# Order of the second-layer row sums within the vector engine's step of a raw-semaphore CIN + MLP kernel

A Trainium2 kernel in raw Bass, reviewed for correctness before it was run.

## The reference

~~~python
import numpy as np
import jax
import jax.numpy as jnp
def _softmax(x, axis=-1):
    return jax.nn.softmax(x, axis=axis)
def _gelu(x):
    return jax.nn.gelu(x, approximate=True)
def _silu(x):
    return jax.nn.silu(x)
def _sigmoid(x):
    return jax.nn.sigmoid(x)
def _layernorm(x, axis=-1, eps=1e-05):
    m = jnp.mean(x, axis=axis, keepdims=True)
    v = jnp.var(x, axis=axis, keepdims=True)
    return (x - m) / jnp.sqrt(v + eps)
def _scatter_add(tgt, idx, src, axis=0):
    return tgt.at[idx].add(src)
def _segment_sum(src, seg, n):
    return jax.ops.segment_sum(src, seg, n)
kernel_name = 'mk_dlrm_tower_d1_rec_r8_5099cc'
def setup_inputs(seed: int=0):
    np.random.seed(seed)
    _w = jnp.asarray
    def _rec_inputs():
        import jax
        import jax.numpy as jnp
        _tk = jax.random.key(seed)
        dense_ctx = jax.random.normal(jax.random.fold_in(_tk, 190), (1024, 16), jnp.float32)
        ids = jnp.stack([jax.random.randint(jax.random.fold_in(_tk, 200 + f), (1024,), 0, v, jnp.int32) for f, v in enumerate([125000, 125000, 125000, 1250, 1000, 1000, 12500, 12500, 1000, 12500, 1000, 1250, 12500, 1250, 1000, 1250, 1000, 12500, 12500, 12500, 12500, 1250, 1000, 1000, 1250, 1000, 1250, 1000, 1250, 1250, 1000, 1000])], axis=1)
        tbl_0 = 0.05 * jax.random.normal(jax.random.fold_in(_tk, 500 + 0), (125000, 64), jnp.float32)
        tbl_1 = 0.05 * jax.random.normal(jax.random.fold_in(_tk, 500 + 1), (125000, 64), jnp.float32)
        tbl_2 = 0.05 * jax.random.normal(jax.random.fold_in(_tk, 500 + 2), (125000, 64), jnp.float32)
        tbl_3 = 0.05 * jax.random.normal(jax.random.fold_in(_tk, 500 + 3), (1250, 64), jnp.float32)
        tbl_4 = 0.05 * jax.random.normal(jax.random.fold_in(_tk, 500 + 4), (1000, 64), jnp.float32)
        tbl_5 = 0.05 * jax.random.normal(jax.random.fold_in(_tk, 500 + 5), (1000, 64), jnp.float32)
        tbl_6 = 0.05 * jax.random.normal(jax.random.fold_in(_tk, 500 + 6), (12500, 64), jnp.float32)
        tbl_7 = 0.05 * jax.random.normal(jax.random.fold_in(_tk, 500 + 7), (12500, 64), jnp.float32)
        tbl_8 = 0.05 * jax.random.normal(jax.random.fold_in(_tk, 500 + 8), (1000, 64), jnp.float32)
        tbl_9 = 0.05 * jax.random.normal(jax.random.fold_in(_tk, 500 + 9), (12500, 64), jnp.float32)
        tbl_10 = 0.05 * jax.random.normal(jax.random.fold_in(_tk, 500 + 10), (1000, 64), jnp.float32)
        tbl_11 = 0.05 * jax.random.normal(jax.random.fold_in(_tk, 500 + 11), (1250, 64), jnp.float32)
        tbl_12 = 0.05 * jax.random.normal(jax.random.fold_in(_tk, 500 + 12), (12500, 64), jnp.float32)
        tbl_13 = 0.05 * jax.random.normal(jax.random.fold_in(_tk, 500 + 13), (1250, 64), jnp.float32)
        tbl_14 = 0.05 * jax.random.normal(jax.random.fold_in(_tk, 500 + 14), (1000, 64), jnp.float32)
        tbl_15 = 0.05 * jax.random.normal(jax.random.fold_in(_tk, 500 + 15), (1250, 64), jnp.float32)
        tbl_16 = 0.05 * jax.random.normal(jax.random.fold_in(_tk, 500 + 16), (1000, 64), jnp.float32)
        tbl_17 = 0.05 * jax.random.normal(jax.random.fold_in(_tk, 500 + 17), (12500, 64), jnp.float32)
        tbl_18 = 0.05 * jax.random.normal(jax.random.fold_in(_tk, 500 + 18), (12500, 64), jnp.float32)
        tbl_19 = 0.05 * jax.random.normal(jax.random.fold_in(_tk, 500 + 19), (12500, 64), jnp.float32)
        tbl_20 = 0.05 * jax.random.normal(jax.random.fold_in(_tk, 500 + 20), (12500, 64), jnp.float32)
        tbl_21 = 0.05 * jax.random.normal(jax.random.fold_in(_tk, 500 + 21), (1250, 64), jnp.float32)
        tbl_22 = 0.05 * jax.random.normal(jax.random.fold_in(_tk, 500 + 22), (1000, 64), jnp.float32)
        tbl_23 = 0.05 * jax.random.normal(jax.random.fold_in(_tk, 500 + 23), (1000, 64), jnp.float32)
        tbl_24 = 0.05 * jax.random.normal(jax.random.fold_in(_tk, 500 + 24), (1250, 64), jnp.float32)
        tbl_25 = 0.05 * jax.random.normal(jax.random.fold_in(_tk, 500 + 25), (1000, 64), jnp.float32)
        tbl_26 = 0.05 * jax.random.normal(jax.random.fold_in(_tk, 500 + 26), (1250, 64), jnp.float32)
        tbl_27 = 0.05 * jax.random.normal(jax.random.fold_in(_tk, 500 + 27), (1000, 64), jnp.float32)
        tbl_28 = 0.05 * jax.random.normal(jax.random.fold_in(_tk, 500 + 28), (1250, 64), jnp.float32)
        tbl_29 = 0.05 * jax.random.normal(jax.random.fold_in(_tk, 500 + 29), (1250, 64), jnp.float32)
        tbl_30 = 0.05 * jax.random.normal(jax.random.fold_in(_tk, 500 + 30), (1000, 64), jnp.float32)
        tbl_31 = 0.05 * jax.random.normal(jax.random.fold_in(_tk, 500 + 31), (1000, 64), jnp.float32)
        _rk = jax.random.fold_in(_tk, 7)
        W_top1 = 0.0693375 * jax.random.normal(jax.random.fold_in(_tk, 801), (208, 512), jnp.float32)
        W_top2 = 0.0441942 * jax.random.normal(jax.random.fold_in(_tk, 802), (512, 256), jnp.float32)
        W_top3 = 0.0625 * jax.random.normal(jax.random.fold_in(_tk, 803), (256, 1), jnp.float32)
        b_top1 = jnp.zeros((512,), jnp.float32)
        b_top2 = jnp.zeros((256,), jnp.float32)
        return (dense_ctx, ids, tbl_0, tbl_1, tbl_2, tbl_3, tbl_4, tbl_5, tbl_6, tbl_7, tbl_8, tbl_9, tbl_10, tbl_11, tbl_12, tbl_13, tbl_14, tbl_15, tbl_16, tbl_17, tbl_18, tbl_19, tbl_20, tbl_21, tbl_22, tbl_23, tbl_24, tbl_25, tbl_26, tbl_27, tbl_28, tbl_29, tbl_30, tbl_31, W_top1, b_top1, W_top2, b_top2, W_top3)
    dense_ctx, ids, tbl_0, tbl_1, tbl_2, tbl_3, tbl_4, tbl_5, tbl_6, tbl_7, tbl_8, tbl_9, tbl_10, tbl_11, tbl_12, tbl_13, tbl_14, tbl_15, tbl_16, tbl_17, tbl_18, tbl_19, tbl_20, tbl_21, tbl_22, tbl_23, tbl_24, tbl_25, tbl_26, tbl_27, tbl_28, tbl_29, tbl_30, tbl_31, W_top1, b_top1, W_top2, b_top2, W_top3 = _rec_inputs()
    def _L0_rec_setup():
        import jax, jax.numpy as jnp
        import numpy as np
        B, F_SIZE, DIM = (256, 32, 64)
        LAYER_SIZES = (128, 128)
        def _cin_forward(inputs, Ws, bs):
            batch, _, dim = inputs.shape
            x0 = inputs
            h = inputs
            finals = []
            n_layers = len(Ws)
            for i in range(n_layers):
                H = h.shape[1]
                M = x0.shape[1]
                z = jnp.einsum('bhd,bmd->bhmd', h, x0).reshape(batch, H * M, dim)
                out = jnp.einsum('bcd,oc->bod', z, Ws[i]) + bs[i][None, :, None]
                out = jax.nn.relu(out)
                size = Ws[i].shape[0]
                if i != n_layers - 1:
                    h = out[:, :size // 2, :]
                    finals.append(out[:, size // 2:, :])
                else:
                    finals.append(out)
            result = jnp.concatenate(finals, axis=1)
            return jnp.sum(result, axis=-1)
        key = jax.random.key(seed)
        k1, k2, k3 = jax.random.split(key, 3)
        inputs = jax.random.normal(k1, (B, F_SIZE, DIM), dtype=jnp.float32)
        W0 = jax.random.normal(k2, (128, F_SIZE * F_SIZE), dtype=jnp.float32) * 0.03
        b0 = jnp.zeros((128,), dtype=jnp.float32)
        W1 = jax.random.normal(k3, (128, 64 * F_SIZE), dtype=jnp.float32) * 0.03
        b1 = jnp.zeros((128,), dtype=jnp.float32)
        return {'inputs': inputs, 'W0': W0, 'b0': b0, 'W1': W1, 'b1': b1}
    _L0_rec_all = _L0_rec_setup()
    _L0_rec_in = {k: v for k, v in _L0_rec_all.items() if k in ('W0', 'b0', 'W1', 'b1')}
    del _L0_rec_all
    return {'dense_ctx': dense_ctx, 'ids': ids, 'tbl_0': tbl_0, 'tbl_1': tbl_1, 'tbl_2': tbl_2, 'tbl_3': tbl_3, 'tbl_4': tbl_4, 'tbl_5': tbl_5, 'tbl_6': tbl_6, 'tbl_7': tbl_7, 'tbl_8': tbl_8, 'tbl_9': tbl_9, 'tbl_10': tbl_10, 'tbl_11': tbl_11, 'tbl_12': tbl_12, 'tbl_13': tbl_13, 'tbl_14': tbl_14, 'tbl_15': tbl_15, 'tbl_16': tbl_16, 'tbl_17': tbl_17, 'tbl_18': tbl_18, 'tbl_19': tbl_19, 'tbl_20': tbl_20, 'tbl_21': tbl_21, 'tbl_22': tbl_22, 'tbl_23': tbl_23, 'tbl_24': tbl_24, 'tbl_25': tbl_25, 'tbl_26': tbl_26, 'tbl_27': tbl_27, 'tbl_28': tbl_28, 'tbl_29': tbl_29, 'tbl_30': tbl_30, 'tbl_31': tbl_31, 'W_top1': W_top1, 'b_top1': b_top1, 'W_top2': W_top2, 'b_top2': b_top2, 'W_top3': W_top3, 'L0_rec_W0': _L0_rec_in['W0'], 'L0_rec_b0': _L0_rec_in['b0'], 'L0_rec_W1': _L0_rec_in['W1'], 'L0_rec_b1': _L0_rec_in['b1']}
def reference(dense_ctx, ids, tbl_0, tbl_1, tbl_2, tbl_3, tbl_4, tbl_5, tbl_6, tbl_7, tbl_8, tbl_9, tbl_10, tbl_11, tbl_12, tbl_13, tbl_14, tbl_15, tbl_16, tbl_17, tbl_18, tbl_19, tbl_20, tbl_21, tbl_22, tbl_23, tbl_24, tbl_25, tbl_26, tbl_27, tbl_28, tbl_29, tbl_30, tbl_31, W_top1, b_top1, W_top2, b_top2, W_top3, L0_rec_W0, L0_rec_b0, L0_rec_W1, L0_rec_b1):
    import jax
    import jax.numpy as jnp
    def _L0_rec_ref(inputs, W0, b0, W1, b1):
        import jax, jax.numpy as jnp
        import numpy as np
        B, F_SIZE, DIM = (256, 32, 64)
        LAYER_SIZES = (128, 128)
        def _cin_forward(inputs, Ws, bs):
            batch, _, dim = inputs.shape
            x0 = inputs
            h = inputs
            finals = []
            n_layers = len(Ws)
            for i in range(n_layers):
                H = h.shape[1]
                M = x0.shape[1]
                z = jnp.einsum('bhd,bmd->bhmd', h, x0).reshape(batch, H * M, dim)
                out = jnp.einsum('bcd,oc->bod', z, Ws[i]) + bs[i][None, :, None]
                out = jax.nn.relu(out)
                size = Ws[i].shape[0]
                if i != n_layers - 1:
                    h = out[:, :size // 2, :]
                    finals.append(out[:, size // 2:, :])
                else:
                    finals.append(out)
            result = jnp.concatenate(finals, axis=1)
            return jnp.sum(result, axis=-1)
        return _cin_forward(inputs, (W0, W1), (b0, b1))
    e = jnp.stack([tbl_0[ids[:, 0]], tbl_1[ids[:, 1]], tbl_2[ids[:, 2]], tbl_3[ids[:, 3]], tbl_4[ids[:, 4]], tbl_5[ids[:, 5]], tbl_6[ids[:, 6]], tbl_7[ids[:, 7]], tbl_8[ids[:, 8]], tbl_9[ids[:, 9]], tbl_10[ids[:, 10]], tbl_11[ids[:, 11]], tbl_12[ids[:, 12]], tbl_13[ids[:, 13]], tbl_14[ids[:, 14]], tbl_15[ids[:, 15]], tbl_16[ids[:, 16]], tbl_17[ids[:, 17]], tbl_18[ids[:, 18]], tbl_19[ids[:, 19]], tbl_20[ids[:, 20]], tbl_21[ids[:, 21]], tbl_22[ids[:, 22]], tbl_23[ids[:, 23]], tbl_24[ids[:, 24]], tbl_25[ids[:, 25]], tbl_26[ids[:, 26]], tbl_27[ids[:, 27]], tbl_28[ids[:, 28]], tbl_29[ids[:, 29]], tbl_30[ids[:, 30]], tbl_31[ids[:, 31]]], axis=1)
    z = _L0_rec_ref(e, L0_rec_W0, L0_rec_b0, L0_rec_W1, L0_rec_b1)
    z = z.reshape(z.shape[0], -1)
    h = jnp.concatenate([z, dense_ctx], axis=1)
    h = jnp.maximum(h @ W_top1 + b_top1, 0.0)
    h = jnp.maximum(h @ W_top2 + b_top2, 0.0)
    y = h @ W_top3
    return y
_drawn_inputs = setup_inputs
def setup_inputs(seed=0):
    import zlib
    import numpy as np
    out = dict(_drawn_inputs(seed))
    spreads = {'b_top1': (0.0, 2.0),
     'b_top2': (0.0, 2.0),
     'L0_rec_b0': (0.0, 0.1),
     'L0_rec_b1': (0.0, 0.568)}
    factors = {'tbl_0': 8.0,
     'tbl_1': 8.0,
     'tbl_2': 8.0,
     'tbl_3': 8.0,
     'tbl_4': 8.0,
     'tbl_5': 8.0,
     'tbl_6': 8.0,
     'tbl_7': 8.0,
     'tbl_8': 8.0,
     'tbl_9': 8.0,
     'tbl_10': 8.0,
     'tbl_11': 8.0,
     'tbl_12': 8.0,
     'tbl_13': 8.0,
     'tbl_14': 8.0,
     'tbl_15': 8.0,
     'tbl_16': 8.0,
     'tbl_17': 8.0,
     'tbl_18': 8.0,
     'tbl_19': 8.0,
     'tbl_20': 8.0,
     'tbl_21': 8.0,
     'tbl_22': 8.0,
     'tbl_23': 8.0,
     'tbl_24': 8.0,
     'tbl_25': 8.0,
     'tbl_26': 8.0,
     'tbl_27': 8.0,
     'tbl_28': 8.0,
     'tbl_29': 8.0,
     'tbl_30': 8.0,
     'tbl_31': 8.0,
     'L0_rec_W0': 8.0,
     'L0_rec_W1': 7.693,
     'dense_ctx': 8.0}
    for name, (base, spread) in spreads.items():
        noise = np.random.default_rng([zlib.crc32(name.encode()), seed]).standard_normal(out[name].shape)
        drawn = base * np.exp(spread * noise) if base else spread * noise
        out[name] = jnp.asarray(drawn.astype(out[name].dtype))
    for name, factor in factors.items():
        out[name] = (out[name] * factor).astype(out[name].dtype)
    return out
~~~

## The kernel before

This version passed the check below.

~~~python
import numpy as np
import concourse.bass as bass
from concourse import mybir
from contextlib import ExitStack
F32 = mybir.dt.float32
F32R = mybir.dt.float32r
I32 = mybir.dt.int32
ALU = mybir.AluOpType
ACT = mybir.ActivationFunctionType
AX = mybir.AxisListType
P = 128
BATCH, FIELDS, DIM, DENSE = 1024, 32, 64, 16
OUT = 128
HID = OUT // 2
QUADS = P // FIELDS
QUAD_ORDER = (0, 2, 1, 3)
ROWS = 16
COLS = ROWS * DIM
BLOCKS = BATCH // ROWS
HALVES = 2
SC = COLS // HALVES
SROWS = ROWS // HALVES
STEPS = BLOCKS * HALVES
LAST = STEPS - 1
BODY = 4
ITERS = STEPS // BODY
LEFT = FIELDS // 2
HBLKS = HID // FIELDS
ROTS = FIELDS // QUADS
LOW = ROTS // 2
GATHERS = FIELDS * ROWS // P
GROUP = P // ROWS
AHEAD = 3
WRITTEN = 16 * 2 * GATHERS
PITCH = BATCH * DIM + 1024
H1, H2 = 512, 256
C1, C2 = H1 // P, H2 // P
MN = BATCH // SC
P1, P2, P3, P4 = (0, 0), (0, LOW), (1, LOW), (1, 0)
def tiles(p, a, b):
    first = p[0] * ROTS + p[1]
    return slice(first + a, first + b)
SPLITS = (tiles(P1, 0, 4), tiles(P2, 0, 4), tiles(P3, 0, 2), tiles(P4, 0, 2))
SIZES = (4, 4, 2, 2)
FIRST = (0, 4, 8, 10)
NSPLIT = sum(SIZES)
WHOLE3, WHOLE4 = tiles(P3, 2, 4), tiles(P4, 2, 4)
def cin_mlp(nc, ids, first_row, tables, dense_t, w0_first, w0_second, w0l_first, w0l_second, w1, b0, b1,
            w_top1, b_top1, w_top2, b_top2, w_top3, y):
    ctx = ExitStack()
    with ctx:
        def sb(name, shape, dt=F32):
            return ctx.enter_context(nc.sbuf_tensor(name, shape, dt))
        def pb(name, shape):
            return ctx.enter_context(nc.psum_tensor(name, shape, F32))
        def sem(name):
            return ctx.enter_context(nc.semaphore(name))
        fields_dram = nc.dram_tensor("fields_dram", (2 * FIELDS, PITCH), F32).ap()
        ids_sb = sb("ids_sb", [P, BLOCKS * GATHERS], I32)
        first_row_sb = sb("first_row_sb", [P, GATHERS], I32)
        idx = [sb(f"idx{b}", [P, GATHERS], I32) for b in range(2)]
        emb = [sb(f"emb{b}", [P, GATHERS, DIM]) for b in range(2)]
        rot_low = [sb(f"rot_low{b}", [P, LOW, SC]) for b in range(4)]
        rot_high = [sb(f"rot_high{b}", [P, LOW, SC]) for b in range(2)]
        xrep = sb("xrep", [P, COLS])
        prod = [sb(f"prod{k}", [P, LOW, SC]) for k in range(4)]
        prod4 = sb("prod4", [P, 2, SC])
        zh = [sb(f"zh{u}", [P, SIZES[u], SC], F32R) for u in range(4)]
        zl = [sb(f"zl{u}", [P, SIZES[u], SC], F32R) for u in range(4)]
        left_x = sb("left_x", [P, SC])
        left_y = sb("left_y", [P, SC])
        left_parts = sb("left_parts", [P, SC], F32R)
        relu0 = sb("relu0", [P, SC])
        relu1 = sb("relu1", [P, SC])
        w0_sb = sb("w0_sb", [P, LOW, OUT])
        w0b_sb = sb("w0b_sb", [P, LOW, OUT])
        w0l_sb = sb("w0l_sb", [P, HALVES, OUT])
        w0lb_sb = sb("w0lb_sb", [P, HALVES, OUT])
        w0l_parts = sb("w0l_parts", [P, HALVES, OUT], F32R)
        w1_sb = sb("w1_sb", [P, HBLKS * ROTS, OUT])
        w1h = sb("w1h", [P, NSPLIT, OUT], F32R)
        w1l = sb("w1l", [P, NSPLIT, OUT], F32R)
        b0_sb = sb("b0_sb", [P, 1])
        b1_sb = sb("b1_sb", [P, 1])
        wt1_sb = sb("wt1_sb", [P, 2, H1])
        bt1_sb = sb("bt1_sb", [P, C1])
        wt2_sb = sb("wt2_sb", [P, C1, H2])
        bt2_sb = sb("bt2_sb", [P, C2])
        wt3_sb = sb("wt3_sb", [P, C2])
        sums0 = sb("sums0", [P, BATCH // 2])
        feat0 = sb("feat0", [P, BATCH])
        feat1 = sb("feat1", [P, BATCH])
        h1_sb = prod
        h2_sb = rot_low[:C2]
        y_sb = xrep
        out0 = pb("out0", [P, SC])
        out1 = pb("out1", [P, SC])
        hrep = [pb(f"hrep{j}", [P, SC]) for j in range(HBLKS)]
        xr = pb("xr", [P, SC])
        lz = pb("lz", [P, SC])
        z4 = pb("z4", [P, 2, SC])
        banks = [t[:, :] for t in (out0, out1, hrep[0], hrep[1], xr, lz)] + [z4[:, 0, :], z4[:, 1, :]]
        ids_loaded = sem("ids_loaded")
        idx_made = sem("idx_made")
        gather_started = sem("gather_started")
        gathered = [sem(f"gathered{b}") for b in range(2)]
        scratch_written = [sem(f"scratch_written{b}") for b in range(2)]
        xrep_loaded = sem("xrep_loaded")
        left_x_loaded = sem("left_x_loaded")
        left_y_loaded = sem("left_y_loaded")
        rot_low_loaded = [sem(f"rot_low_loaded{b}") for b in range(4)]
        rot_high_loaded = [sem(f"rot_high_loaded{b}") for b in range(2)]
        w0_loaded = sem("w0_loaded")
        w1_loaded = sem("w1_loaded")
        bias_loaded = sem("bias_loaded")
        top_loaded = sem("top_loaded")
        w0_folded = sem("w0_folded")
        w0l_rounded = sem("w0l_rounded")
        w0l_split = sem("w0l_split")
        w1_rounded = sem("w1_rounded")
        w1_split = sem("w1_split")
        zeroed = sem("zeroed")
        xr_copied = sem("xr_copied")
        x_made = sem("x_made")
        p1_made = sem("p1_made")
        p2_made = sem("p2_made")
        p3_made = sem("p3_made")
        z4_made = sem("z4_made")
        p4_made = sem("p4_made")
        zh_made = [sem(f"zh_made{u}") for u in range(4)]
        zl_made = [sem(f"zl_made{u}") for u in range(4)]
        split_used = [sem(f"split_used{u}") for u in range(4)]
        whole3_used = sem("whole3_used")
        whole4_used = sem("whole4_used")
        l0_done = sem("l0_done")
        hrep0_made = sem("hrep0_made")
        hrep1_made = sem("hrep1_made")
        relu0_made = sem("relu0_made")
        relu1_made = sem("relu1_made")
        sum0_made = sem("sum0_made")
        sum1_made = sem("sum1_made")
        left_copied = sem("left_copied")
        left_made = sem("left_made")
        left_rounded = sem("left_rounded")
        left_split = sem("left_split")
        feat0_made = sem("feat0_made")
        h1_done = sem("h1_done")
        h1_made = sem("h1_made")
        h2_done = sem("h2_done")
        h2_made = sem("h2_made")
        y_done = sem("y_done")
        y_made = sem("y_made")
        y_stored = sem("y_stored")
        block = ctx.enter_context(nc.Block())
        def known(i):
            return isinstance(i, int)
        def is_past(i, c, m):
            return not known(i) or BODY * i + c > m
        def is_up_to(i, c, m):
            return not known(i) or BODY * i + c <= m
        @block.gpsimd
        def _(pool):
            def number_rows(n, b):
                pool.tensor_tensor(idx[b][:, :], ids_sb[:, bass.ds(n * GATHERS, GATHERS)], first_row_sb[:, :],
                                   ALU.add).then_inc(idx_made, 1)
            def gather(b, g):
                pool.indirect_dma_start(
                    out=emb[b][:, g, :], out_offset=None, in_=tables,
                    in_offset=bass.IndirectOffsetOnAxis(ap=idx[b][:, g:g + 1], axis=0),
                ).then_inc(gathered[b], 16)
            def gathers(i, c):
                n, b = i * 2 + c // 2 + AHEAD, (c // 2 + AHEAD) % 2
                if c % 2 == 0:
                    pool.wait_ge(idx_made, n + 1)
                    pool.sem_inc(gather_started, 1)
                for g in range(c % 2 * 2, c % 2 * 2 + 2):
                    gather(b, g)
            def low_part(m, u, product):
                pool.wait_ge(zh_made[u], m + 1)
                if not known(m) or m > 0:
                    pool.wait_ge(split_used[u], m)
                pool.tensor_tensor(zl[u][:, :, :], product[:, 0:SIZES[u], :], zh[u][:, :, :].bitcast(F32),
                                   ALU.subtract).then_inc(zl_made[u], 1)
            def step(i, c):
                m = i * BODY + c
                if is_up_to(i, c, LAST - 2 * AHEAD):
                    gathers(i, c)
                low_part(m, 0, prod[1])
                low_part(m, 1, prod[2])
                low_part(m, 2, prod[3])
                if c % 2 and is_up_to(i, c, LAST - 2 * AHEAD - 2):
                    n, b = i * 2 + c // 2 + AHEAD + 1, (c // 2 + AHEAD + 1) % 2
                    pool.wait_ge(scratch_written[b], (i + (c // 2 + AHEAD + 1) // 2) * WRITTEN)
                    number_rows(n, b)
            pool.wait_ge(ids_loaded, 32)
            for n in range(AHEAD):
                if n >= 2:
                    pool.wait_ge(scratch_written[n % 2], WRITTEN)
                number_rows(n, n % 2)
                pool.wait_ge(idx_made, n + 1)
                for g in range(GATHERS):
                    gather(n % 2, g)
            pool.wait_ge(scratch_written[AHEAD % 2], AHEAD // 2 * WRITTEN)
            number_rows(AHEAD, AHEAD % 2)
            for c in range(BODY):
                step(0, c)
            with pool.Fori(1, ITERS - 2) as i:
                for c in range(BODY):
                    step(i, c)
            for k in (ITERS - 2, ITERS - 1):
                for c in range(BODY):
                    step(k, c)
        @block.sync
        def _(sp):
            def write_scratch(n, b, nth):
                sp.wait_ge(gathered[b], nth * (16 * GATHERS))
                for g in range(GATHERS):
                    for c in range(2):
                        row = c * FIELDS + g * GROUP
                        sp.dma_start(
                            fields_dram[row:row + GROUP, bass.ds(n * COLS, COLS)].rearrange("f (r d) -> r f d", d=DIM),
                            emb[b][:, g, :]).then_inc(scratch_written[b], 16)
            def load_rotations(m, high, tile, loaded):
                for q in QUAD_ORDER:
                    first = high * LOW * QUADS + q
                    rows = fields_dram[first:first + FIELDS, bass.ds(m * SC, SC)]
                    src = bass.AP(tensor=rows.tensor, offset=rows.offset,
                                  ap=[[PITCH, FIELDS], [QUADS * PITCH, LOW], [1, SC]])
                    sp.dma_start(tile[q * FIELDS:(q + 1) * FIELDS, :, :], src).then_inc(loaded, 16)
            def load_low(m, b):
                load_rotations(m, 0, rot_low[b], rot_low_loaded[b])
            def load_high(m, b):
                load_rotations(m, 1, rot_high[b], rot_high_loaded[b])
            def load_xrep(n):
                for q in QUAD_ORDER:
                    sp.dma_start(xrep[q * FIELDS:(q + 1) * FIELDS, :],
                                 fields_dram[0:FIELDS, bass.ds(n * COLS, COLS)]).then_inc(xrep_loaded, 16)
            def load_left(n, tile, row, loaded):
                for q in QUAD_ORDER:
                    sp.dma_start(tile[q * FIELDS:(q + 1) * FIELDS, :],
                                 fields_dram[row:row + LEFT, bass.ds(n * COLS, COLS)].rearrange(
                                     "i (h c) -> i h c", h=HALVES)).then_inc(loaded, 16)
            def step(i, c):
                m = i * BODY + c
                if c % HALVES and is_up_to(i, c, LAST - 4):
                    n, b = i * 2 + (c + 3) // 2, (c + 3) // 2 % 2
                    sp.wait_ge(scratch_written[b], (i + (c + 3) // 4 + 1) * WRITTEN)
                    sp.wait_ge(xr_copied, m + 3)
                    load_xrep(n)
                    sp.wait_ge(left_copied, n)
                    load_left(n, left_x, 0, left_x_loaded)
                    sp.wait_ge(left_made, n)
                    load_left(n, left_y, LEFT, left_y_loaded)
                if is_up_to(i, c, LAST - 2):
                    sp.wait_ge(p3_made, m + 1)
                    load_high(m + 2, c % 2)
                if is_up_to(i, c, LAST - 4):
                    b = (c // 2) % 2
                    if c % 2 == 0:
                        sp.wait_ge(scratch_written[b], (i + (c // 2 + 2) // 2 + 1) * WRITTEN)
                    sp.wait_ge(p4_made, m + 1)
                    load_low(m + 4, c)
                if c % HALVES and is_up_to(i, c, LAST - 6):
                    n, b = i * 2 + c // 2 + AHEAD, (c // 2 + AHEAD) % 2
                    write_scratch(n, b, i + (c // 2 + AHEAD) // 2 + 1)
            sp.dma_start(ids_sb[:, :], ids).then_inc(ids_loaded, 16)
            sp.dma_start(first_row_sb[:, :], first_row).then_inc(ids_loaded, 16)
            write_scratch(0, 0, 1)
            sp.wait_ge(scratch_written[0], WRITTEN)
            load_xrep(0)
            load_low(0, 0)
            load_left(0, left_x, 0, left_x_loaded)
            load_left(0, left_y, LEFT, left_y_loaded)
            load_low(1, 1)
            load_high(0, 0)
            write_scratch(1, 1, 1)
            load_high(1, 1)
            sp.wait_ge(scratch_written[1], WRITTEN)
            sp.wait_ge(xr_copied, 2)
            load_xrep(1)
            sp.wait_ge(left_copied, 1)
            load_left(1, left_x, 0, left_x_loaded)
            sp.wait_ge(left_made, 1)
            load_left(1, left_y, LEFT, left_y_loaded)
            load_low(2, 2)
            load_low(3, 3)
            write_scratch(2, 0, 2)
            for c in range(BODY):
                step(0, c)
            with sp.Fori(1, ITERS - 2) as i:
                for c in range(BODY):
                    step(i, c)
            for k in (ITERS - 2, ITERS - 1):
                for c in range(BODY):
                    step(k, c)
            sp.wait_ge(y_made, MN)
            sp.dma_start(y.rearrange("b o -> o b"), y_sb[0:1, :]).then_inc(y_stored, 16)
            sp.wait_ge(y_stored, 16)
        @block.scalar
        def _(act):
            def copy_x(m, c):
                if c == 0:
                    act.wait_ge(xrep_loaded, (m // 2 + 1) * (16 * QUADS) if known(m) else m * (8 * QUADS) + 16 * QUADS)
                if is_past(m, 0, 0) if not known(m) else m > 0:
                    act.wait_ge(x_made, m)
                act.activation(xr[:, :], xrep[:, c * SC:(c + 1) * SC], ACT.Copy).then_inc(xr_copied, 1)
            def copy_left(n):
                act.wait_ge(left_x_loaded, (n + 1) * (16 * QUADS))
                if not known(n) or n > 0:
                    act.wait_ge(left_split, n)
                act.activation(lz[:, :], left_x[:, :], ACT.Copy).then_inc(left_copied, 1)
            def round_left(n):
                act.wait_ge(left_made, n + 1)
                if not known(n) or n > 0:
                    act.wait_ge(l0_done, n * 2)
                act.activation(left_parts[:, :], lz[:, :], ACT.Copy).then_inc(left_rounded, 1)
            def round_split(m, u, made, product):
                act.wait_ge(made, m + 1)
                if not known(m) or m > 0:
                    act.wait_ge(split_used[u], m)
                act.activation(zh[u][:, :, :], product, ACT.Copy).then_inc(zh_made[u], 1)
            def finish_l1(m):
                act.wait_ge(split_used[3], m + 1)
                if not known(m) or m > 0:
                    act.wait_ge(sum1_made, m)
                act.activation(relu1[:, :], out1[:, :], ACT.Relu, bias=b1_sb[:, :]).then_inc(relu1_made, 1)
            def replicate_h(m, j, made):
                rows = HID if j == 0 else FIELDS
                for c in range(P // rows):
                    to = slice(c * rows, (c + 1) * rows)
                    h = slice(0, HID) if j == 0 else slice((c + j) % HBLKS * FIELDS, ((c + j) % HBLKS + 1) * FIELDS)
                    op = act.activation(hrep[j][to, :], out0[h, :], ACT.Relu, bias=b0_sb[h, :])
                op.then_inc(made, 1)
            def replicate_h0(m):
                act.wait_ge(l0_done, m + 1)
                if not known(m) or m > 0:
                    act.wait_ge(p2_made, m)
                replicate_h(m, 0, hrep0_made)
            def replicate_h1(m):
                if not known(m) or m > 0:
                    act.wait_ge(p4_made, m)
                replicate_h(m, 1, hrep1_made)
            def finish_l0(m, b, pair):
                if b == 0 and (not known(pair) or pair > 0):
                    act.wait_ge(sum0_made, pair)
                act.activation(relu0[b * HID:(b + 1) * HID, :], out0[HID:P, :], ACT.Relu,
                               bias=b0_sb[HID:P, :]).then_inc(relu0_made, 1)
            def step(i, c):
                m = i * BODY + c
                b = c % HALVES
                if is_up_to(i, c, LAST - 2):
                    copy_x(m + 2, b)
                if b == 0 and is_up_to(i, c, LAST - 2):
                    copy_left(i * 2 + (c + 2) // 2)
                if b == 1 and is_up_to(i, c, LAST - 1):
                    round_left(i * 2 + (c + 1) // 2)
                round_split(m, 0, p1_made, prod[1][:, :, :])
                if is_past(i, c, 0):
                    finish_l1(m - 1)
                round_split(m, 1, p2_made, prod[2][:, :, :])
                round_split(m, 2, p3_made, prod[3][:, 0:SIZES[2], :])
                if is_up_to(i, c, LAST - 1):
                    replicate_h0(m + 1)
                    finish_l0(m + 1, 1 - b, i * 2 + (c + 1) // 2)
                round_split(m, 3, z4_made, z4[:, :, :])
                if is_up_to(i, c, LAST - 1):
                    replicate_h1(m + 1)
            act.dma_start(w0_sb[:, :, :], w0_first).then_inc(w0_loaded, 16)
            act.dma_start(w0b_sb[:, :, :], w0_second).then_inc(w0_loaded, 16)
            act.dma_start(w0l_sb[:, :, :], w0l_first).then_inc(w0_loaded, 16)
            act.dma_start(w0lb_sb[:, :, :], w0l_second).then_inc(w0_loaded, 16)
            act.dma_start(b0_sb[:, :], b0).then_inc(bias_loaded, 16)
            act.dma_start(b1_sb[:, :], b1).then_inc(bias_loaded, 16)
            act.dma_start(w1_sb[:, :, :], w1).then_inc(w1_loaded, 16)
            act.wait_ge(w0_folded, 4)
            act.activation(w0l_parts[:, :, :], w0l_sb[:, :, :], ACT.Copy).then_inc(w0l_rounded, 1)
            act.wait_ge(w1_loaded, 16)
            for u in range(4):
                act.activation(w1h[:, FIRST[u]:FIRST[u] + SIZES[u], :], w1_sb[:, SPLITS[u], :],
                               ACT.Copy).then_inc(w1_rounded, 1)
            act.wait_ge(bias_loaded, 32)
            copy_x(0, 0)
            copy_left(0)
            copy_x(1, 1)
            round_left(0)
            replicate_h0(0)
            finish_l0(0, 0, 0)
            replicate_h1(0)
            for c in range(BODY):
                step(0, c)
            act.wait_ge(zeroed, 1)
            act.dma_start(feat0[0:DENSE, :], dense_t).then_inc(top_loaded, 16)
            act.dma_start(wt1_sb[:, :, :], w_top1).then_inc(top_loaded, 16)
            act.dma_start(bt1_sb[:, :], b_top1).then_inc(top_loaded, 16)
            act.dma_start(wt2_sb[:, :, :], w_top2).then_inc(top_loaded, 16)
            act.dma_start(bt2_sb[:, :], b_top2).then_inc(top_loaded, 16)
            act.dma_start(wt3_sb[:, :], w_top3).then_inc(top_loaded, 16)
            with act.Fori(1, ITERS - 1) as i:
                for c in range(BODY):
                    step(i, c)
            for c in range(BODY):
                step(ITERS - 1, c)
            act.wait_ge(sum0_made, BLOCKS)
            to = feat0[HID:P, :].rearrange("p (m b r) -> p b m r", b=HALVES, r=SROWS)
            for b in range(HALVES):
                act.activation(to[:, b], sums0[b * HID:(b + 1) * HID, :].rearrange("p (m r) -> p m r", r=SROWS),
                               ACT.Copy).then_inc(feat0_made, 1)
            finish_l1(LAST)
            act.wait_ge(top_loaded, 96)
            for j in range(C1 * MN):
                c, half = j // MN, j % MN
                act.wait_ge(h1_done, j + 1)
                act.activation(h1_sb[c][:, half, :], banks[j], ACT.Relu, bias=bt1_sb[:, c:c + 1]).then_inc(h1_made, 1)
            for j in range(C2 * MN):
                c, half = j // MN, j % MN
                act.wait_ge(h2_done, j + 1)
                act.activation(h2_sb[c][:, half, :], banks[j], ACT.Relu, bias=bt2_sb[:, c:c + 1]).then_inc(h2_made, 1)
            for half in range(MN):
                act.wait_ge(y_done, half + 1)
                act.activation(y_sb[0:1, half * SC:(half + 1) * SC], banks[C2 * MN + half][0:1, :],
                               ACT.Copy).then_inc(y_made, 1)
        @block.vector
        def _(dve):
            def repeated(ap, times):
                return ap[:, :].unsqueeze(1).broadcast_to([P, times, SC])
            def products_l0(m, c, nth):
                dve.wait_ge(xr_copied, m + 1)
                dve.wait_ge(rot_low_loaded[c], nth * (16 * QUADS))
                if not known(m) or m > 0:
                    dve.wait_ge(l0_done, m)
                nc.vector.tensor_tensor(prod[0][:, :, :], repeated(xr, LOW), rot_low[c][:, :, :],
                                        ALU.mult).then_inc(x_made, 1)
            def left_products(n):
                dve.wait_ge(left_copied, n + 1)
                dve.wait_ge(left_y_loaded, (n + 1) * (16 * QUADS))
                nc.vector.tensor_tensor(lz[:, :], lz[:, :], left_y[:, :], ALU.mult).then_inc(left_made, 1)
            def left_low(n):
                dve.wait_ge(left_rounded, n + 1)
                nc.vector.tensor_tensor(left_parts[HID:P, :], lz[HID:P, :], left_parts[HID:P, :].bitcast(F32),
                                        ALU.subtract).then_inc(left_split, 1)
            def low_part4(m):
                dve.wait_ge(zh_made[3], m + 1)
                if not known(m) or m > 0:
                    dve.wait_ge(split_used[3], m)
                nc.vector.tensor_tensor(zl[3][:, :, :], z4[:, :, :], zh[3][:, :, :].bitcast(F32),
                                        ALU.subtract).then_inc(zl_made[3], 1)
            def sum_l0(pair):
                dve.wait_ge(relu0_made, (pair + 1) * 2)
                nc.vector.tensor_reduce(sums0[:, bass.ds(pair * SROWS, SROWS)],
                                        relu0[:, :].rearrange("p (r d) -> p r d", d=DIM),
                                        AX.X, ALU.add).then_inc(sum0_made, 1)
            def sum_l1(m):
                dve.wait_ge(relu1_made, m + 1)
                nc.vector.tensor_reduce(feat1[:, bass.ds(m * SROWS, SROWS)],
                                        relu1[:, :].rearrange("p (r d) -> p r d", d=DIM),
                                        AX.X, ALU.add).then_inc(sum1_made, 1)
            def step(i, c):
                m = i * BODY + c
                b = c % HALVES
                later = not known(m) or m > 0
                low = rot_low[c]
                high = rot_high[b]
                if is_up_to(i, c, LAST - 1):
                    products_l0(m + 1, (c + 1) % 4, i + (c + 1) // 4 + 1)
                if b == 1 and is_up_to(i, c, LAST - 1):
                    left_products(i * 2 + (c + 1) // 2)
                if later:
                    low_part4(m - 1)
                dve.wait_ge(hrep0_made, m + 1)
                if later:
                    dve.wait_ge(zl_made[0], m)
                nc.vector.tensor_tensor(prod[1][:, :, :], repeated(hrep[0], LOW), low[:, :, :],
                                        ALU.mult).then_inc(p1_made, 1)
                if b == 1:
                    if is_up_to(i, c, LAST - 1):
                        left_low(i * 2 + (c + 1) // 2)
                    sum_l0(i * 2 + c // 2)
                dve.wait_ge(rot_high_loaded[b], (i * 2 + c // 2 + 1) * (16 * QUADS))
                if later:
                    dve.wait_ge(zl_made[1], m)
                nc.vector.tensor_tensor(prod[2][:, :, :], repeated(hrep[0], LOW), high[:, :, :],
                                        ALU.mult).then_inc(p2_made, 1)
                if later:
                    sum_l1(m - 1)
                dve.wait_ge(hrep1_made, m + 1)
                if later:
                    dve.wait_ge(zl_made[2], m)
                    dve.wait_ge(whole3_used, m)
                nc.vector.tensor_tensor(prod[3][:, :, :], repeated(hrep[1], LOW), high[:, :, :],
                                        ALU.mult).then_inc(p3_made, 1)
                nc.vector.tensor_tensor(z4[:, :, :], repeated(hrep[1], 2), low[:, 0:2, :], ALU.mult).then_inc(z4_made, 1)
                if later:
                    dve.wait_ge(whole4_used, m)
                nc.vector.tensor_tensor(prod4[:, :, :], repeated(hrep[1], 2), low[:, 2:4, :],
                                        ALU.mult).then_inc(p4_made, 1)
            nc.vector.memset(feat0[:, :], 0.0).then_inc(zeroed, 1)
            dve.wait_ge(w0_loaded, 64)
            for rows, k in ((slice(FIELDS, HID), slice(0, 1)), (slice(HID, P), slice(0, 1)), (slice(0, P), slice(1, LOW))):
                nc.vector.tensor_tensor(w0_sb[rows, k, :], w0_sb[rows, k, :], w0b_sb[rows, k, :],
                                        ALU.add).then_inc(w0_folded, 1)
            nc.vector.tensor_tensor(w0l_sb[:, :, :], w0l_sb[:, :, :], w0lb_sb[:, :, :], ALU.add).then_inc(w0_folded, 1)
            dve.wait_ge(w0l_rounded, 1)
            for q in (1, 3):
                rows = slice(q * FIELDS, (q + 1) * FIELDS)
                nc.vector.tensor_tensor(w0l_parts[rows, :, :], w0l_sb[rows, :, :],
                                        w0l_parts[rows, :, :].bitcast(F32), ALU.subtract).then_inc(w0l_split, 1)
            for u in range(4):
                part = slice(FIRST[u], FIRST[u] + SIZES[u])
                dve.wait_ge(w1_rounded, u + 1)
                nc.vector.tensor_tensor(w1l[:, part, :], w1_sb[:, SPLITS[u], :], w1h[:, part, :].bitcast(F32),
                                        ALU.subtract).then_inc(w1_split, 1)
            products_l0(0, 0, 1)
            left_products(0)
            left_low(0)
            for c in range(BODY):
                step(0, c)
            with dve.Fori(1, ITERS - 1) as i:
                for c in range(BODY):
                    step(i, c)
            for c in range(BODY):
                step(ITERS - 1, c)
            low_part4(LAST)
            sum_l1(LAST)
        @block.tensor
        def _(pe):
            def matmuls_l0(m, half, n):
                pe.wait_ge(x_made, m + 1)
                if not known(m) or m > 0:
                    pe.wait_ge(hrep1_made, m)
                    pe.wait_ge(relu0_made, m)
                for t in range(LOW):
                    nc.tensor.matmul(out0[:, :], w0_sb[:, t, :], prod[0][:, t, :], start=t == 0, stop=False)
                pe.wait_ge(left_split, n + 1)
                nc.tensor.matmul(out0[:, :], w0l_parts[:, half, :], left_parts[:, :],
                                 start=False, stop=True).then_inc(l0_done, 1)
            def whole(tiles, product, used, start):
                for t in range(2):
                    mm = nc.tensor.matmul(out1[:, :], w1_sb[:, tiles.start + t, :], product[:, t, :],
                                          start=start and t == 0, stop=False)
                mm.then_inc(used, 1)
            def split(m, u, stop):
                pe.wait_ge(zl_made[u], m + 1)
                for t in range(SIZES[u]):
                    k = FIRST[u] + t
                    for part, (w, z) in enumerate(((w1h, zh[u]), (w1l, zh[u]), (w1h, zl[u]))):
                        mm = nc.tensor.matmul(out1[:, :], w[:, k, :], z[:, t, :], start=False,
                                              stop=stop and t == SIZES[u] - 1 and part == 2)
                mm.then_inc(split_used[u], 1)
            def step(i, c):
                m = i * BODY + c
                if is_past(i, c, 0):
                    split(m - 1, 1, False)
                    split(m - 1, 2, False)
                    split(m - 1, 3, True)
                if is_up_to(i, c, LAST - 1):
                    matmuls_l0(m + 1, (c + 1) % HALVES, i * 2 + (c + 1) // 2)
                pe.wait_ge(p3_made, m + 1)
                if is_past(i, c, 0):
                    pe.wait_ge(relu1_made, m)
                whole(WHOLE3, prod[3][:, 2:4, :], whole3_used, True)
                pe.wait_ge(p4_made, m + 1)
                whole(WHOLE4, prod4, whole4_used, False)
                split(m, 0, False)
            pe.wait_ge(w0_folded, 4)
            pe.wait_ge(w0l_split, 2)
            matmuls_l0(0, 0, 0)
            pe.wait_ge(w1_split, 4)
            for c in range(BODY):
                step(0, c)
            with pe.Fori(1, ITERS - 1) as i:
                for c in range(BODY):
                    step(i, c)
            for c in range(BODY):
                step(ITERS - 1, c)
            split(LAST, 1, False)
            split(LAST, 2, False)
            split(LAST, 3, True)
            pe.wait_ge(top_loaded, 96)
            pe.wait_ge(feat0_made, 2)
            pe.wait_ge(sum1_made, STEPS)
            for c in range(C1):
                for half in range(MN):
                    cols = slice(half * SC, (half + 1) * SC)
                    for k, feat in enumerate((feat0, feat1)):
                        mm = nc.tensor.matmul(banks[c * MN + half], wt1_sb[:, k, c * P:(c + 1) * P], feat[:, cols],
                                              start=k == 0, stop=k == 1)
                    mm.then_inc(h1_done, 1)
            pe.wait_ge(h1_made, C1 * MN)
            for c in range(C2):
                for half in range(MN):
                    for k in range(C1):
                        mm = nc.tensor.matmul(banks[c * MN + half], wt2_sb[:, k, c * P:(c + 1) * P],
                                              h1_sb[k][:, half, :], start=k == 0, stop=k == C1 - 1)
                    mm.then_inc(h2_done, 1)
            pe.wait_ge(h2_made, C2 * MN)
            for half in range(MN):
                for k in range(C2):
                    mm = nc.tensor.matmul(banks[C2 * MN + half][0:1, :], wt3_sb[:, k:k + 1], h2_sb[k][:, half, :],
                                          start=k == 0, stop=k == C2 - 1)
                mm.then_inc(y_done, 1)
def lay_out(inputs):
    a = {name: np.asarray(v) for name, v in inputs.items()}
    i = np.arange(FIELDS)
    w0 = a["L0_rec_W0"].reshape(OUT, FIELDS, FIELDS)
    w1 = a["L0_rec_W1"].reshape(OUT, HID, FIELDS)
    first = np.stack([w0[:, i, (i + r) % FIELDS].T for r in range(LEFT + 1)])
    second = np.stack([w0[:, (i + r) % FIELDS, i].T for r in range(LEFT + 1)])
    w1r = np.stack([np.stack([w1[:, j * FIELDS + i, (i + r) % FIELDS].T for j in range(HBLKS)])
                    for r in range(FIELDS)])
    w1r = w1r.reshape(ROTS, QUADS, HBLKS, FIELDS, OUT)
    w1q = np.stack([np.stack([w1r[:, q, (q + j) % HBLKS] for j in range(HBLKS)])
                    for q in range(QUADS)])
    full = lambda w: w[:LEFT].reshape(LOW, P, OUT).transpose(1, 0, 2)
    def left(w):
        t = np.zeros((QUADS, LEFT, HALVES, HALVES, OUT), w.dtype)
        for half in range(HALVES):
            t[:, :, half, half, :] = w[LEFT, :LEFT]
        return t.reshape(P, HALVES, OUT)
    stacked = [a[f"tbl_{f}"] for f in range(FIELDS)]
    first_row = np.array([sum(t.shape[0] for t in stacked[:f]) for f in range(FIELDS)], np.int32)
    top1 = a["W_top1"]
    pad = np.zeros((HID - DENSE, H1), top1.dtype)
    tile0 = np.concatenate([top1[HID + OUT:], pad, top1[:HID]])
    return {
        "ids": a["ids"].reshape(BLOCKS, ROWS, GATHERS, GROUP).transpose(1, 3, 0, 2).reshape(P, BLOCKS * GATHERS),
        "first_row": np.tile(first_row.reshape(GATHERS, GROUP).T, (ROWS, 1)),
        "dense_t": a["dense_ctx"].T,
        "w0_first": full(first), "w0_second": full(second),
        "w0l_first": left(first), "w0l_second": left(second),
        "w1": w1q.transpose(0, 3, 1, 2, 4).reshape(P, HBLKS * ROTS, OUT),
        "b0": a["L0_rec_b0"].reshape(P, 1), "b1": a["L0_rec_b1"].reshape(P, 1),
        "w_top1": np.stack([tile0, top1[HID:HID + OUT]], axis=1),
        "b_top1": a["b_top1"].reshape(C1, P).T,
        "w_top2": a["W_top2"].reshape(C1, P, H2).transpose(1, 0, 2),
        "b_top2": a["b_top2"].reshape(C2, P).T,
        "w_top3": a["W_top3"].reshape(C2, P).T,
        "tables": np.concatenate(stacked),
    }
def kernel(**inputs):
    import concourse.bacc as bacc
    from concourse.bass_utils import run_bass_kernel_spmd
    nc = bacc.Bacc("TRN2", target_bir_lowering=False, num_devices=1)
    arrays, aps = {}, {}
    for name, a in lay_out(inputs).items():
        a = np.ascontiguousarray(a)
        arrays[f"in_{name}"] = a
        aps[name] = nc.dram_tensor(f"in_{name}", a.shape, mybir.dt.from_np(a.dtype), kind="ExternalInput").ap()
    y = nc.dram_tensor("out_y", (BATCH, 1), F32, kind="ExternalOutput").ap()
    cin_mlp(nc, y=y, **aps)
    r = run_bass_kernel_spmd(nc, [arrays], core_ids=[0])
    return r.results[0]["out_y"]
~~~

## The change

The vector engine's step makes the products that feed the scalar, pool and tensor engines, and also sums the previous step's second-layer relu over DIM. The change issues that sum last, after the products for `prod[3]`, `z4` and `prod4`. Those products, and the engines waiting on `p3_made`, `z4_made` and `p4_made`, then no longer wait behind the reduction or its `relu1_made` wait. Indices and semaphore counts are kept.

~~~diff
--- before.py
+++ after.py
@@ -479,10 +479,8 @@
                 if later:
                     dve.wait_ge(zl_made[1], m)
                 nc.vector.tensor_tensor(prod[2][:, :, :], repeated(hrep[0], LOW), high[:, :, :],
                                         ALU.mult).then_inc(p2_made, 1)
-                if later:
-                    sum_l1(m - 1)
                 dve.wait_ge(hrep1_made, m + 1)
                 if later:
                     dve.wait_ge(zl_made[2], m)
                     dve.wait_ge(whole3_used, m)
@@ -492,8 +490,10 @@
                 if later:
                     dve.wait_ge(whole4_used, m)
                 nc.vector.tensor_tensor(prod4[:, :, :], repeated(hrep[1], 2), low[:, 2:4, :],
                                         ALU.mult).then_inc(p4_made, 1)
+                if later:
+                    sum_l1(m - 1)
             nc.vector.memset(feat0[:, :], 0.0).then_inc(zeroed, 1)
             dve.wait_ge(w0_loaded, 64)
             for rows, k in ((slice(FIELDS, HID), slice(0, 1)), (slice(HID, P), slice(0, 1)), (slice(0, P), slice(1, LOW))):
                 nc.vector.tensor_tensor(w0_sb[rows, k, :], w0_sb[rows, k, :], w0b_sb[rows, k, :],
~~~

## The check

The check is the build for the chip, then a run in the instruction-level simulator with its race detector on. The run must end, and the outputs must be finite and agree with the reference within bounds. The ways it can end:

A. it passes
B. a data race: two accesses to the same memory (SBUF, PSUM or DRAM) that nothing orders, a PSUM bank conflict among them
C. a semaphore race: a wait that different increments can meet, or an increment or clear that is not ordered with a wait and can change what the wait sees
D. deadlock or hang: instructions wait on each other for ever, whether the build finds the cycle, the simulator stops, or the run times out
E. NaN or inf turns up in an output or on the way
F. wrong values: finite, but they differ from the reference by more than the check allows
G. a read of memory that was never written or still holds another tile's data, or an access out of bounds
H. the build refuses the kernel: no space, an operand or instruction that the hardware rules do not allow, or a check of the builder such as low-precision accumulation
I. the chip stops the program with an error

## The review, before the run

Only `sum_l1(m - 1)` moves, so two things matter. One is what the later increment of `sum1_made` delays. The other is what the later wait on `relu1_made` no longer orders.

**Counts.** Step 0 makes no sum, steps 1 to 127 sum 0 to 126, and the tail `sum_l1(LAST)` makes the 128th. The tensor engine's `pe.wait_ge(sum1_made, STEPS)` wants 128. The loop body is never `known`, so `later` holds there. The `feat1` columns are unchanged.

**`relu1`.** `finish_l1(m)` writes it after `act.wait_ge(sum1_made, m)`, which means sums 0 to m-1 are done. The sum reads it after `dve.wait_ge(relu1_made, m + 1)`. Both directions hold at the new place.

**Deadlock.** At the end of vector step m the engine waits for `relu1_made >= m`, from `finish_l1(m-1)` in scalar step m.
- That call needs `sum1_made >= m-1`, reached at the end of vector step m-1.
- It needs `split_used[3] >= m`. The tensor engine gives this at the start of its step m, after `zl_made[1]`, `zl_made[2]` and `zl_made[3]` reach m.
- `zl_made[3]` comes from `low_part4(m-1)`, early in vector step m. The other two need only scalar step m-1 and the pool.
- Scalar work ahead of it needs `x_made >= m+2`, `left_made` and `p1_made >= m+1`, all made earlier in vector step m.

The products now ahead of the sum need `whole3_used >= m` and `whole4_used >= m`, from tensor step m-1. That step needs `relu1_made >= m-1`, hence `sum1_made >= m-2`, from the end of vector step m-2. Every edge points back and no cycle forms. The sync queue's `p3_made` and `p4_made` now precede the sum, so loads are not held by it.

**Lost ordering.** The writes of `prod[3]`, `z4` and `prod4` no longer follow the `relu1_made` wait.
- `prod[3]`: the scalar and pool reads are covered by `dve.wait_ge(zl_made[2], m)`, since the pool waits for `zh_made[2]` first. The matmul reads are covered by `whole3_used`.
- `prod4`: its only reader is covered by `whole4_used`.
- `z4`, scalar read: `low_part4(m-1)` waits for `zh_made[3] >= m` earlier in the same step.
- `z4`, vector read: `low_part4(m-1)` reads `z4`, and the same engine overwrites it later in the step. This deserves the least trust. Before, a loop ran `zl_made[3]`, `split_used[3]`, `relu1_made` and back to the vector engine, so the read was proven complete by semaphore. Now only program order remains, with `prod[1]`, `prod[2]` and `prod[3]` between.

The stale-data hazard that the Trainium skill's VectorE page measures on one engine is a read after a write. This is a write after a read, in a strict FIFO. The passing version already relies on in-order completion. `load_low` waits only for `p4_made`, although `prod[1]` and `z4` read the same `rot_low` tile earlier. `replicate_h` increments only on its last activation. A detector that demands a semaphore even for a write after a read on one engine would still object.

**PSUM banks.** The sum touches only SBUF. `hrep[1]` is rewritten after `p4_made` and `hrep[0]` after `p2_made`. `out1` is restarted after the tensor engine's own `relu1_made` wait. No cross-engine pair depended on the old place.

**DMA buffers.** `rot_high` is reloaded after `p3_made` and `rot_low` after `p4_made`, each following every vector read of that tile. Their load semaphores are waited on before the next load is issued.

**Tail.** `banks`, `h1_sb = prod` and `h2_sb` are reused only after `sum1_made` reaches 128, and the vector engine's last instruction makes that increment.

**Numerics, shapes, build.** The instructions and operands are the same. No value changes and nothing new is allocated.

Chances: A 0.75, B 0.17, C 0.01, D 0.03, E 0.01, F 0.01, G 0.01, H 0.005, I 0.005.

Forecast: A

## The result

The version failed with a data race.

~~~text
RaceCondition: Single-core race (core 0)
WRITE(z4) without proper synchronization with prior op READ(z4) which is DVE instruction #23, but this WRITE is only synchronized with DVE instructions through #22.
Prior Instruction I-1474 : DVE TensorTensor wait:S[zh_made3]>=1 out=[dt.float32r@zl3_set:[[1024, 128], [1, 1024]]] in=[dt.float32@z4_set:[[1024, 128], [1, 1024]], dt.float32@zh3_set:[[1024, 128], [1, 1024]]] op=AluOpType.subtract  update:S[zl_made3]++1
Current Instruction I-1489 : DVE TensorTensor out=[dt.float32@z4_set:[[1024, 128], [1, 1024]]] in=[dt.float32@hrep1_set:[[512, 128], [0, 2], [1, 512]], dt.float32@rot_low1_set:[[2048, 128], [1, 1024]]] op=AluOpType.mult  update:S[z4_made]++1
~~~

## The repair

A later version passed the same check. Against the failing version:

~~~diff
--- before.py
+++ after.py
@@ -486,6 +486,8 @@
                     dve.wait_ge(whole3_used, m)
                 nc.vector.tensor_tensor(prod[3][:, :, :], repeated(hrep[1], LOW), high[:, :, :],
                                         ALU.mult).then_inc(p3_made, 1)
+                if later:
+                    dve.wait_ge(zl_made[3], m)
                 nc.vector.tensor_tensor(z4[:, :, :], repeated(hrep[1], 2), low[:, 0:2, :], ALU.mult).then_inc(z4_made, 1)
                 if later:
                     dve.wait_ge(whole4_used, m)
~~~

## Why

The fault is an ordering on `z4` that the moved `sum_l1(m - 1)` used to supply. In vector step m, `low_part4(m - 1)` reads `z4`, and later in the same step `repeated(hrep[1], 2), low[:, 0:2, :]` overwrites it. Both run on the vector engine, and no wait between them refers directly to that read.

Before the change, the sum stood between the two and its `dve.wait_ge(relu1_made, m + 1)` closed a loop:
- `low_part4(m - 1)` raises `zl_made[3]` to m.
- The tensor engine's `split(m - 1, 3, True)` waits for that and raises `split_used[3]`.
- `finish_l1(m - 1)` waits for `split_used[3]` and raises `relu1_made`.
- The vector engine waits for `relu1_made >= m`, and only then wrote `z4`.

With the sum after `prod4`, this wait comes after the `z4` write.

The tool's numbers can be counted out, starting from 1.
- Set-up gives 11 vector instructions: the memset, three `w0_sb` folds, one `w0l_sb` fold, two `w0l_parts` splits and four `w1l` splits.
- `products_l0(0, 0, 1)`, `left_products(0)` and `left_low(0)` are #12 to #14.
- Step 0 gives `products_l0` and five products, #15 to #20: `products_l0` is #15, `prod[1]` #16, `prod[2]` #17, `prod[3]` #18, `z4` #19 and `prod4` #20.
- Step 1 opens with `products_l0` as #21, `left_products(1)` as #22 and `low_part4(0)` as #23.

So #23 is the read, which agrees with its `wait:S[zh_made3]>=1`. The writer reads `rot_low1`, which agrees with c = 1.

The high-water mark of #22 also follows. `left_low(1)` waits for `left_rounded >= 2`. `round_left(1)` gives that after `left_made >= 2`, which is the increment of #22. The other waits before the write reach no further. `hrep1_made >= 2` comes from scalar step 0 after `p4_made >= 1`. `zl_made[1]`, `zl_made[2]` and `whole3_used` at 1 come from pool and tensor work on step 0. Nothing carries #23.

Step 1 is the first step in which `later` holds, so it is the first trip that can fail. By the code, later steps lack the same edge: `whole3_used >= m` comes from tensor step m-1, which has only waited for `zl_made[3] >= m - 1`.

The repair adds `dve.wait_ge(zl_made[3], m)` under `if later:` just before the write. Each `low_part4` makes one increment, so the value m is exactly the completion of `low_part4(m - 1)`. The incrementing instruction is earlier in the same stream, so the wait adds no cycle. It is a real ordering: the overwrite cannot start until the read has signalled completion. It keeps the sum in its new place. The neighbouring waits on `whole3_used` and `whole4_used` protect `prod[3]` and `prod4` from the tensor engine and have no part in this.

The runs do not show whether the read and the write could ever overlap in time, nor what the repair costs. The failing run stops at its first report, but the passing repair shows that this one wait was enough for the check.

## On a chip

Harm on a chip is not shown, and it looks unlikely: between the read and the write stand `prod[1]`, `left_low`, `sum_l0`, `prod[2]` and `prod[3]` in step 1. The Trainium skill's "VectorE: DVE Perf Modes" page measures a read-after-write hazard on that engine and says one intervening operation removes it; it reports no measurement of a write after a read. The program has not been run on a chip here.

## The review in hindsight

The review found the right place and the right lost loop: it named `z4`, the vector read in `low_part4(m-1)`, and said that "Now only program order remains". It then forecast A, with B at 0.17.

The step that went wrong is "This is a write after a read, in a strict FIFO. The passing version already relies on in-order completion." The two examples do not support the conclusion. In `load_low` and `replicate_h`, one increment stands for earlier instructions of the same engine, but the consumer still waits on that semaphore. The `z4` write waited on nothing that covered the read. The tool's wording "synchronized with DVE instructions through #22" accepts the first kind and refuses the second.

The passing code offered better evidence. On the vector engine, no instruction there overwrites bytes that an earlier instruction of the engine read or wrote, or reads bytes that an earlier one wrote, without a semaphore chain. `left_low` reads `lz` after `left_rounded`, which follows `left_made`. `low_part4` reads `z4` after `zh_made[3]`, which follows `z4_made`. `left_products` rewrites `lz` after `left_copied`, which follows `left_split`. Looking for one accepted counterexample to the rule, and finding none, would have been a reason to put B well above 0.17.

Its deadlock and count arguments were sound: the failing run stopped in step 1 and says little about them, but the repaired version, which keeps the sum's new place and its counts, passed.

## What to carry to other kernels

When an instruction is moved in a kernel with hand-written semaphores, list what its waits proved for the instructions after it, not only what it needs itself. Include pairs on one engine: this race detector does not take program order on the vector engine as ordering a write after a read. A semaphore the reader already increments can be waited on by the same engine just before the overwrite, with the count taken from the reader's own trip.
